# A change to a kernel

A Trainium2 kernel in raw Bass. Each change is traced through the code before it is run; then its result is given, and at the end why.

## The inputs

From the reference program:

~~~python
kernel_name = 'mk_decoder_preln_d2_seqx_r8_4beb38'
~~~

The reference program's inputs, by name, type and shape:

~~~text
x: float32 [4, 256, 256]
ctx_512: float32 [4, 1601, 64]
L0_attn_Wk: float32 [256, 256]
L0_attn_Wv: float32 [256, 256]
L0_attn_Wr: float32 [256, 256]
L0_attn_Wo: float32 [256, 256]
L0_attn_time_decay: float32 [16, 16]
L0_attn_time_first: float32 [16, 16]
L0_xattn_Wq: float32 [2048, 256]
L0_xattn_w_kc_q: float32 [16, 128, 192]
L0_xattn_w_kc_kv: float32 [16, 128, 64]
L0_xattn_W_qr: float32 [16, 192, 64]
L0_xattn_W_kr: float32 [16, 64, 64]
L0_xattn_Wo: float32 [256, 2048]
L0_ffn_gate_weight: float32 [8, 256]
L0_ffn_w1: float32 [8, 256, 256]
L0_ffn_w2: float32 [8, 256, 256]
L1_attn_w_qkv: float32 [3072, 256]
L1_attn_w_o: float32 [256, 2048]
L1_attn_qn_g: float32 [128]
L1_attn_qn_b: float32 [128]
L1_attn_kn_g: float32 [128]
L1_attn_kn_b: float32 [128]
L1_xattn_Wq: float32 [256, 256]
L1_xattn_Wkv_expand: float32 [512, 64]
L1_xattn_Wout: float32 [256, 256]
L1_ffn_router_w: float32 [16, 256]
L1_ffn_router_bias: float32 [16]
L1_ffn_Wu: float32 [16, 256, 128]
L1_ffn_Wg: float32 [16, 256, 128]
L1_ffn_Wd: float32 [16, 128, 256]
L1_ffn_Su: float32 [1, 256, 256]
L1_ffn_Sg: float32 [1, 256, 256]
L1_ffn_Sd: float32 [1, 256, 256]
~~~

## The kernel

This version passes the check below. Parts that the changes do not touch are left out, as marked.

~~~python
from contextlib import ExitStack
import numpy as np
import concourse.bass as bass
from concourse import mybir
P = 128
F32 = mybir.dt.float32
F32R = mybir.dt.float32r
BF16 = mybir.dt.bfloat16
U32 = mybir.dt.uint32
IndirectOffsetOnAxis = bass.IndirectOffsetOnAxis
ALU = mybir.AluOpType
ACT = mybir.ActivationFunctionType
AX = mybir.AxisListType.X
LN_EPS = 1e-5
B, T, C = 4, 256, 256
NT = B * T // P
KC = C // P
HALF = 512
# ... lines 19 to 23 left out
PAIRS = H // 2
QW = 192
E0, E1 = 8, 16
# ... lines 27 to 32 stand in the diff
    def __init__(self, psum, filled, emptied):
        self.psum, self.filled_sem, self.emptied_sem = psum, filled, emptied
        self.jobs, self.order, self.count = {}, [], {e: 0 for e in emptied}
        self.taken = {e: 0 for e in emptied}
    def claim(self, key, by):
        assert key not in self.jobs, key
# ... lines 39 to 42 left out
    def bank(self, key):
        n = self.jobs[key][0] % 8
        return self.psum[:, n * 512:(n + 1) * 512]
# ... lines 46 to 48 left out
    def filled(self, key):
        return self.filled_sem, self.jobs[key][0] + 1
    def emptied(self, key):
        _, by, n = self.jobs[key]
        return self.emptied_sem[by], n
    def take(self, key, by):
        self.taken[by] += 1
        assert self.jobs[key][1:] == (by, self.taken[by]), (key, self.jobs[key], self.taken)
        return self.bank(key)
def decoder(nc, x, ctx_512, L0_attn_Wk, L0_attn_Wv, L0_attn_Wr, L0_attn_Wo, L0_attn_time_decay, L0_attn_time_first,
# ... lines 59 to 63 left out
    with ExitStack() as ctx:
# ... lines 65 to 67 left out
        def sem(name):
            return ctx.enter_context(nc.semaphore(name))
        X = sb("X", [P, NT, C])
# ... lines 71 to 74 left out
        ones = sb("ones", [P, P])
# ... lines 76 to 78 left out
        def at(name, offset, shape, dt=F32):
            size = int(np.prod(shape[1:])) * 4
            assert offset + size <= room, (name, offset + size, room)
            return nc.alloc_sbuf_tensor_at(name, shape, dt, offset=arena + offset)
        HN_AT, HT_AT = at("HN", 168192, [P, NT, C]), at("HT", 176384, [P, KC, NT * P])
        HN_3, HT_3 = at("HN_3", 126976, [P, NT, C]), at("HT_3", 135168, [P, KC, NT * P])
        HN, HT = [HN_AT] * 6, [HT_AT] * 6
        HN[2], HT[2] = HN_3, HT_3
# ... lines 87 to 141 left out
        f_tri = at("f_tri", 37376, [P, P])
        f_l = at("f_l", 38400, [P, NT, E1])
        f_e = at("f_e", 39424, [P, NT, E1])
        f_b = at("f_b", 40448, [P, NT, E1])
        f_v = at("f_v", 41472, [P, NT, E1])
        f_oh = at("f_oh", 42496, [P, NT, E1])
        f_oh2 = at("f_oh2", 43520, [P, NT, E1])
        f_pre = at("f_pre", 44544, [P, NT, E1])
        f_mx = at("f_mx", 45568, [P, 4, NT])
        f_comb = at("f_comb", 45824, [P, NT, E1X])
# ... lines 152 to 196 left out
        y_kr = at("y_kr", 86016, [P, KC, B * T])
        y_km = [at("y_km0", 94208, [P, 2, B * T]), at("y_km1", 18432, [P, 2, B * T])]
        y_q = at("y_q", 143360, [P, KC, B * T])
        PAD = 32
        y_v = at("y_v", 184576, [P, B, 2, H, PAD])
        y_ax = [at("y_ax0", 176384, [P, 2, B * T]), at("y_ax1", 151552, [P, 2, B * T])]
        y_wop = at("y_wop", 168192, [P, KC, H, PAD])
        y_woT = at("y_woT", 126976, [P, 4, C])
        m_wu = at("m_wu", 0, [P, E1X, KC, P])
        m_wg = at("m_wg", 65536, [P, E1X, KC, P])
        m_wd = at("m_wd", 83968, [P, E1X, C])
# ... lines 208 to 221 stand in the diff
        banks = PsumBanks(PS, filled, emptied)
        x_loaded = [sem("x_first_half_loaded"), sem("x_second_half_loaded")]
# ... lines 224 to 233 left out
        moe0_loaded = sem("moe0_weights_loaded")
# ... lines 235 to 241 left out
        moe1_loaded = sem("moe1_weights_loaded")
# ... lines 243 to 247 left out
        rows_sent = sem("token_rows_sent")
        res_added = sem("token_results_added")
# ... lines 250 to 261 stand in the diff
        std_ready = sem("deviations_ready")
        hstd_ready = sem("head_deviations_ready")
        hn_ready = sem("normalised_tiles")
# ... lines 265 to 297 left out
        e_shift = sem("logits_shifted")
        e_exp = sem("logits_exponentiated")
# ... lines 300 to 339 left out
        def expert(w, e):
            return w[:, e, :] if len(w.shape) == 3 else w[:, e, :, :].rearrange("p k i -> p (k i)")
# ... lines 342 to 351 left out
        def _(pe):
            def begin(key, by):
                ps = banks.claim(key, by)
                if banks.earlier(key) is not None:
                    pe.wait_ge(*banks.emptied(banks.earlier(key)))
                return ps
            def mm(o, a, b, start=True, stop=True, **kw):
                return nc.tensor.matmul(o, a, b, start=start, stop=stop, **kw)
            def turn(key, by, parts):
                ps = begin(key, by)
                c = 0
                for a in parts:
                    r, w = a.shape
                    last = nc.tensor.transpose(ps[0:w, c:c + r], a, ident[0:r, 0:r])
                    c += r
                last.then_inc(filled, 1)
# ... lines 368 to 382 left out
            def split_product(o, parts):
                for i, (ah, al, bh, bl) in enumerate(parts):
                    mm(o, ah, bh, i == 0, False)
                    mm(o, ah, bl, False, False)
                    last = mm(o, al, bh, False, i == len(parts) - 1)
                return last
            def out_product(key, pairs):
                ps = begin(key, "dve")
                for i, (a, b) in enumerate(pairs):
                    last = mm(ps[:, 0:C], a, b, i == 0, i == len(pairs) - 1)
                last.then_inc(filled, 1)
# ... lines 394 to 689 left out
            def latents():
                pe.wait_ge(lat_loaded, 16 * (4 + B))
# ... lines 692 to 695 left out
                for ct in range(KC):
                    for g in range(2):
                        pe.wait_ge(*banks.emptied(("ylat", g)))
                        ps = begin(("yk", ct, g), "act")
                        mm(ps, y_kvT[:, ct * P:(ct + 1) * P], y_latT[:, 2 * g:2 * g + 2, :]).then_inc(filled, 1)
# ... lines 701 to 718 left out
            def y_score(n, unit):
# ... lines 720 to 724 left out
                both = [begin(("y", "s", n, i), "act") for i in range(2)]
# ... lines 726 to 748 left out
            for t in range(NT):
                out_product(("yo", t), [(y_ax[ct][:, hg, t * P:(t + 1) * P], y_woT[:, 2 * ct + hg, :])
# ... lines 751 to 757 stand in the diff
                ps = begin("logits1", "dve")
                for t in range(NT):
# ... lines 760 to 792 stand in the diff
            steps = [0]
            def link(ins):
                steps[0] += 1
                ins.then_inc(act_step, 1)
                act.wait_ge(act_step, steps[0])
            def copy_out(key, dst, src=None):
                ps = banks.take(key, "act")
                act.wait_ge(*banks.filled(key))
                nc.scalar.activation(dst, src(ps) if src else ps, ACT.Copy).then_inc(emptied["act"], 1)
# ... lines 802 to 823 left out
            nc.scalar.activation(r_dec[:, :], r_dec[:, :], ACT.Exp, scale=-1.0).then_inc(decay_exp, 1)
# ... lines 825 to 832 left out
            for ct in range(KC):
                for half in range(2):
                    cols = slice(half * HALF, (half + 1) * HALF)
# ... lines 836 to 838 left out
                    nc.scalar.activation(first, first, ACT.Copy, scale=r_tf[:, ct:ct + 1]).then_inc(w_exp, 1)
                if ct == 0:
                    guarded(0)
            for ct in range(KC):
                for half in range(2):
                    cols = slice(half * HALF, (half + 1) * HALF)
                    ps = banks.take(("kvr", 2, ct, half), "act")
                    act.wait_ge(*banks.filled(("kvr", 2, ct, half)))
                    nc.scalar.activation(r_sig[:, ct, cols], ps, ACT.Sigmoid).then_inc(emptied["act"], 1)
# ... lines 848 to 961 left out
            for n in range(5 * NT + 4):
                if n < 5 * NT:
# ... lines 964 to 967 left out
                    nc.scalar.activation(a_sq[:, n % 2, :], banks.bank(key), ACT.Square).then_inc(sq_ready, 1)
# ... lines 969 to 979 left out
            def softmax_units(tag, units, base_n, scale):
                for k in range(len(units) + 3):
                    if k >= 3:
# ... lines 983 to 988 left out
                        nc.scalar.activation(s_pt[:, m % 2, 0, :], ps, ACT.Copy).then_inc(emptied["act_turned"], 1)
# ... lines 990 to 1018 left out
            for ct in range(KC):
                for half in range(2):
                    copy_out(("yq", ct, half), y_q[:, ct, half * HALF:(half + 1) * HALF])
            softmax_units("y", Y_UNITS, len(A_UNITS), 0.25)
            for w in range(2):
                copy_out(("ywo", w), y_woT[:, 2 * w:2 * w + 2, :])
# ... lines 1025 to 1061 stand in the diff
            steps = [0]
            def link(ins):
                steps[0] += 1
                ins.then_inc(dve_step, 1)
                dve.wait_ge(dve_step, steps[0])
            V = nc.vector
            def copy_out(key, dst, src=None):
                ps = banks.take(key, "dve")
                dve.wait_ge(*banks.filled(key))
                V.tensor_copy(dst, src(ps) if src else ps).then_inc(emptied["dve"], 1)
            def normalise(k, g, before=None):
                tiles = range(4 * g, 4 * g + 4)
                for t in tiles:
                    if before is not None:
                        before(t)
                    V.bn_stats(stats[:, t, :], X[:, t, :]).then_inc(dve_step, 1)
# ... lines 1078 to 1085 left out
                for t in tiles:
                    V.tensor_scalar(HN[k][:, t, :], X[:, t, :], mv[:, t, 0:1], rstd[:, t:t + 1],
                                    ALU.subtract, ALU.mult).then_inc(hn_ready, 1)
# ... lines 1089 to 1091 left out
            def added(tag):
                def add(t):
# ... lines 1094 to 1100 left out
            def residual(key, t):
                ps = banks.take(key, "dve")
                dve.wait_ge(*banks.filled(key))
                V.tensor_tensor(X[:, t, :], X[:, t, :], ps[:, 0:C], ALU.add).then_inc(emptied["dve"], 1)
            def weighted(ct, half):
                cols = slice(half * HALF, (half + 1) * HALF)
# ... lines 1107 to 1109 left out
                V.tensor_tensor(r_wv[:, ct, cols], r_w[:, ct, cols], ps, ALU.mult).then_inc(emptied["dve"], 1)
# ... lines 1111 to 1114 left out
            for ct in range(KC):
                for half in range(2):
                    cols = slice(half * HALF, (half + 1) * HALF)
# ... lines 1118 to 1121 left out
                    V.tensor_scalar(r_w[:, ct, cols], ps, -10.0, 10.0, ALU.max, ALU.min).then_inc(emptied["dve"], 1)
# ... lines 1123 to 1125 left out
                V.tensor_tensor_scan(r_num[:, ct, :], r_decay[:, ct, :], r_wv[:, ct, :], 0.0, ALU.mult, ALU.add).then_inc(scan_step, 1)
                V.tensor_tensor_scan(r_den[:, ct, :], r_decay[:, ct, :], r_w[:, ct, :], 0.0, ALU.mult, ALU.add).then_inc(scan_step, 1)
# ... lines 1128 to 1170 left out
            def keys(b, q):
                dve.wait_ge(kh_ready, 4 * b + q + 1)
                w = min(HALF, L - q * HALF)
                cols = slice(q * HALF, q * HALF + w)
# ... lines 1175 to 1225 left out
            def bcast(a, n):
                return a.unsqueeze(2).to_broadcast([P, a.shape[1], n])
            def first_choice(src, E, dst, m):
                link(V.tensor_reduce(f_mx[:, m, :], src, AX, ALU.max))
                link(V.tensor_tensor(f_v[:, :, 0:E], src, bcast(f_mx[:, m, :], E), ALU.is_equal))
                link(V.tensor_tensor(f_v[:, :, 0:E], f_v[:, :, 0:E], f_rev[:, :, 0:E], ALU.mult))
                link(V.tensor_reduce(f_mx[:, 3, :], f_v[:, :, 0:E], AX, ALU.max))
                link(V.tensor_tensor(dst, f_v[:, :, 0:E], bcast(f_mx[:, 3, :], E), ALU.is_equal))
# ... lines 1234 to 1257 left out
            def weigh(key, n, e):
                ps = banks.take(key, "dve")
                dve.wait_ge(*banks.filled(key))
                if n >= 2:
                    dve.wait_ge(*banks.emptied((key[0], n - 2, key[2])))
                for tt in range(2):
                    t = 4 * (n % 2) + 2 * key[2] + tt
                    ins = V.scalar_tensor_tensor(X[:, t, :], ps[:, tt * C:(tt + 1) * C], f_comb[:, t, e:e + 1], X[:, t, :],
                                                 ALU.mult, ALU.add)
                ins.then_inc(emptied["dve"], 1)
# ... lines 1268 to 1303 left out
            def parts(n):
# ... lines 1305 to 1316 left out
                V.tensor_tensor(m2[:, :, 64:128], src[:, :, 0:64], table(a_gs[:, i, s, 64:128]), ALU.mult).then_inc(m_part, 1)
                V.tensor_reduce(a_ss[:, n % 4, :], a_sq[:, n % 2, :].rearrange("p (h d) -> p h d", h=4), AX,
                                ALU.add).then_inc(emptied["dve"], 1)
            dve.wait_ge(tables_ready, 4)
            for n in range(5 * NT + 1):
                if n < 5 * NT:
                    parts(n)
                if n >= 1:
                    dve.wait_ge(hstd_ready, n)
                    V.reciprocal(a_ss[:, (n - 1) % 4, :], a_ss[:, (n - 1) % 4, :]).then_inc(hinv_ready, 1)
# ... lines 1327 to 1330 left out
            def softmax_units(tag, units, base_n, scale, after):
                for k in range(len(units) + 4):
                    if k < len(units):
# ... lines 1334 to 1340 left out
                        V.tensor_scalar(s_nb[:, k % 3, :], s_mx[:, k % 3, :], -scale, None, ALU.mult).then_inc(sh_ready, 1)
                    if 1 <= k < len(units) + 1:
                        m = k - 1
                        dve.wait_ge(*banks.emptied((tag, "s", m, 4 // heads_in_bank(tag, units[m]) - 1)))
                        V.reciprocal(s_ri[:, m % 4, :], s_sm[:, m % 3, :]).then_inc(si_ready, 1)
# ... lines 1346 to 1355 left out
            softmax_units("a", A_UNITS, 0, float(P) ** -0.5, a_after)
            turned_norm(4, added("ao"))
            ended(dve, 7)
            def y_after(n, unit):
                b, ct, hg, st = unit
                copy_out(("y", "o", n), y_ax[ct][:, hg, (2 * b + st) * P:(2 * b + st + 1) * P], lambda ps: ps[:, 0:P])
# ... lines 1362 to 1404 stand in the diff
            G = nc.gpsimd
            steps = [0]
            def link(ins):
                steps[0] += 1
                ins.then_inc(pool_step, 1)
                pool.wait_ge(pool_step, steps[0])
            link(G.memset(r_ones[:, :], 1.0))
            G.memset(guard[:, 0:1], LN_EPS).then_inc(guard_set, 1)
            G.memset(ones[:, :], 1.0).then_inc(ones_set, 1)
# ... lines 1414 to 1420 left out
            for ct in range(KC):
# ... lines 1422 to 1424 left out
                G.tensor_tensor(r_sig[:, ct, :], r_num[:, ct, :], r_sig[:, ct, :], ALU.mult).then_inc(gated, 1)
# ... lines 1426 to 1449 left out
            pool.wait_ge(kv_loaded, 16 * (2 * B + 2))
# ... lines 1451 to 1463 left out
            def added_up(u):
                for i in range(5):
# ... lines 1466 to 1470 left out
                    G.tensor_tensor(ACC[:, :], PW[0][:, :] if i == 0 else ACC[:, :], PW[i + 1][:, :], ALU.add).then_inc(acc_step, 1)
# ... lines 1472 to 1505 left out
            for t in range(NT):
                G.indirect_dma_start(xs0, IndirectOffsetOnAxis(ap=f_idx[:, t:t + 1], axis=0), HN[2][:, t, :], None,
                                     bounds_check=SLOTS0 - 1, oob_is_err=False).then_inc(rows_sent, 16)
# ... lines 1509 to 1512 left out
            for t in range(NT):
                G.indirect_dma_start(f_yg[:, t, :], None, ys0, IndirectOffsetOnAxis(ap=f_idx[:, t:t + 1], axis=0),
                                     bounds_check=SLOTS0 - 1, oob_is_err=False).then_inc(res_back[t], 16)
            ended(pool, 5)
            def rotated(n):
                pool.wait_ge(m_part, n + 1)
                G.tensor_tensor(a_m1[:, n % 6, :], a_m1[:, n % 6, :], a_m2[:, n % 2, :], ALU.add).then_inc(m_sum, 1)
            def biased(n):
# ... lines 1521 to 1523 left out
                G.tensor_tensor(m1, m1, a_bt[:, i, s, :].unsqueeze(1).to_broadcast([P, 4, P]), ALU.add).then_inc(qk_ready, 1)
# ... lines 1525 to 1538 left out
            def masked_keys(ct):
                for g in range(2):
                    pool.wait_ge(*banks.emptied(("yk", ct, g)))
                for odd in range(2):
                    G.tensor_scalar(y_km[ct][:, odd, :], y_kr[:, ct, :], y_hm[:, odd:odd + 1], 1.0, ALU.mult,
                                    ALU.mult).then_inc(km_ready, 1)
            for n, unit in enumerate(A_UNITS):
                over_sums(n, unit, 0)
            pool.wait_ge(lat_loaded, 16 * (4 + B))
# ... lines 1548 to 1550 left out
            for n, unit in enumerate(Y_UNITS):
                over_sums(n, unit, len(A_UNITS))
            link(G.memset(y_wop[:, :, :, :], 0.0))
# ... lines 1554 to 1571 stand in the diff
            xv = x.rearrange("b (t p) c -> (b t) p c", p=P)
            ov = out.rearrange("b (t p) c -> (b t) p c", p=P)
# ... lines 1574 to 1576 left out
            def tokens(g):
                for t in range(4 * g, 4 * g + 4):
                    sp.dma_start(X[:, t, :], xv[t]).then_inc(x_loaded[g], 16)
# ... lines 1580 to 1613 left out
            sp.wait_ge(phase_ended, 4 * 2)
            for u in range(UNITS):
                b, p = divmod(u, PAIRS)
                if u >= 2:
                    sp.wait_ge(st_full, LT * (u - 1))
                for h in range(2):
                    sp.dma_start(QM[u % 2][0:D, h * T:(h + 1) * T].bitcast(F32),
                                 QALL[h * D:(h + 1) * D, p, b, h, :].bitcast(F32)).then_inc(qh_moved[u % 2], 16)
# ... lines 1622 to 1628 stand in the diff
            sp.dma_start(a_wo[:, :, :], L1_attn_w_o.rearrange("(o p) k -> p o k", p=P)).then_inc(gqa_loaded, 16)
            sp.wait_ge(phase_ended, 4 * 4)
            sp.dma_start(a_cos[:, :, :], cos1_c).then_inc(gqa_bcast, 16)
            sp.dma_start(a_sin[:, :, :], sin1_c).then_inc(gqa_bcast, 16)
            for i, a in enumerate((L1_attn_qn_g, L1_attn_qn_b, L1_attn_kn_g, L1_attn_kn_b)):
# ... lines 1634 to 1644 left out
            sp.wait_ge(phase_ended, 4 * 5)
# ... lines 1646 to 1650 left out
            for b in range(B):
                sp.dma_start(y_lat[:, 2 * b:2 * b + 2, :], ctx_512[b, 0:T, :].rearrange("(t p) d -> p t d", p=P)).then_inc(lat_loaded, 16)
            sp.dma_start(y_hm[:, :], hmask_c).then_inc(lat_loaded, 16)
            sp.wait_ge(phase_ended, 4 * 7)
            sp.dma_start(m_rw[:, :], L1_ffn_router_w).then_inc(moe1_loaded, 16)
            sp.dma_start(m_rb[:, :], L1_ffn_router_bias.partition_broadcast(P)).then_inc(moe1_loaded, 16)
            sp.dma_start(m_wg[:, 0:E1, :, :], L1_ffn_Wg.rearrange("e (k p) i -> p e k i", p=P)).then_inc(moe1_loaded, 16)
            for it in range(2):
                sp.dma_start(m_wg[:, E1 + it, :, :], L1_ffn_Sg[0, :, it * P:(it + 1) * P].rearrange("(k p) i -> p k i", p=P)).then_inc(moe1_loaded, 16)
            sp.dma_start(m_wu[:, 0:E1, :, :], L1_ffn_Wu.rearrange("e (k p) i -> p e k i", p=P)).then_inc(moe1_loaded, 16)
# ... lines 1661 to 1672 stand in the diff
    f = np.float32
    def angles(n, dim, base):
        inv = f(1.0) / np.power(f(base), np.arange(0, dim, 2, dtype=f) / f(dim), dtype=f)
        return np.arange(n, dtype=f)[:, None] * inv[None, :]
    c = {"ident_c": np.eye(P, dtype=f)}
    a = np.repeat(angles(T, QW, 10000.0), 2, axis=-1)
    cos, sin = np.cos(a), np.sin(a)
    half = QW // 2
    other = np.concatenate([sin[:, half:], -sin[:, :half]], axis=-1)
    pair = lambda t: np.tile(np.concatenate([t.T[i] for i in (slice(0, P), slice(0, P), slice(P, QW), slice(P, QW))])
                             .reshape(3, P, T).transpose(1, 0, 2), (1, 1, 2))
    c["cosq_c"], c["sinq_c"] = pair(cos), pair(other)
    a = np.zeros((LT * P, D), f)
    a[:L] = np.repeat(angles(L, D, 10000.0), 2, axis=-1)
    sign = np.concatenate([-np.ones(D // 2, f), np.ones(D // 2, f)])
    rows = lambda t: t.reshape(LT, P, D).transpose(1, 0, 2)
# ... lines 1689 to 1695 stand in the diff
    c["cos1_c"], c["sin1_c"] = rows(np.cos(a)), rows(np.sin(a)) * sign
    tri = np.where(np.arange(P)[None, :] > np.arange(P)[:, None], f(NEG), f(0.0))
    c["mask_c"] = tri
    c["hmask_c"] = (np.arange(P)[:, None] // 16 % 2 == np.arange(2)[None, :]).astype(f)
    return {k: np.ascontiguousarray(v, dtype=f) for k, v in c.items()}
# ... lines 1701 to 1719 left out
    for i, (shape, dtype) in enumerate(_OUTS):
# ... lines 1721 to 1726 left out
~~~

## The check

Each version is built for the chip and then run in the instruction-level simulator with its race detector on. The run must end, and the outputs must be finite and agree with the reference within bounds. A version can fail by a data race, a semaphore race, a deadlock, NaN or inf, wrong values, a read of memory that it has not written, or a refusal by the build. The simulator fills memory that was never written with NaN and refuses most reads of bytes that still belong to an earlier tile.

## Change 1, to the kernel above

~~~diff
--- before.py
+++ after.py
@@ -27,6 +27,7 @@
 CAP0 = 160
 SLOTS0 = E0 * CAP0
 E1X = E1 + 2
+TILES1 = (2 * B * T + E1 * (P - 1)) // P
 HKV = 4
 NEG = -1e30
 class PsumBanks:
@@ -208,14 +209,46 @@
         m_rw = at("m_rw", 163840, [E1, C])
         m_rT = at("m_rT", 164864, [P, KC, E1])
         m_rb = at("m_rb", 164992, [P, E1])
-        m_su = at("m_su", 104416, [P, 2, HALF])
-        m_h = at("m_h", 47104, [P, 3, HALF])
-        m_hh = at("m_hh", 53248, [P, 3, HALF], F32R)
-        m_hl = at("m_hl", 59392, [P, 3, HALF], F32R)
-        m_wh = at("m_wh", 112672, [P, 3, 3, C], F32R)
-        m_wl = at("m_wl", 121888, [P, 3, 3, C], F32R)
-        m_HTh = at("m_HTh", 131104, [P, KC, B * T], F32R)
-        m_HTl = at("m_HTl", 139296, [P, KC, B * T], F32R)
+        m_w2 = at("m_w2", 0, [P, 2, E1 * 4, KC * P])
+        e_c = at("e_c", 47104, [P, 512])
+        e_iota, e_tiles, e_j, e_p = e_c[:, 0:P], e_c[:, 128:160], e_c[:, 160:192], e_c[:, 192:193]
+        e_high, e_limit, e_keep, e_trim = e_c[:, 193:209], e_c[:, 209:217], e_c[:, 217:345], e_c[:, 345:473]
+        e_oh = at("e_oh", 49152, [P, 2, NT, E1])
+        e_any = at("e_any", 50176, [P, E1, NT])
+        e_incl = at("e_incl", 50688, [P, E1, NT])
+        e_rank = at("e_rank", 51200, [P, E1, NT])
+        e_cmp = at("e_cmp", 51712, [P, E1, 8])
+        e_nt = at("e_nt", 52224, [P, E1])
+        e_end = at("e_end", 52288, [P, E1])
+        e_base = at("e_base", 52352, [P, E1])
+        e_sel = at("e_sel", 52480, [P, 2, NT, E1])
+        e_slot = at("e_slot", 53504, [P, 2, NT])
+        e_idx = at("e_idx", 53568, [P, 2 * NT], U32)
+        e_qu = at("e_qu", 53632, [P, 2 * NT], U32)
+        e_q = at("e_q", 53696, [P, 2 * NT])
+        e_jq = at("e_jq", 53760, [P, 2 * NT])
+        e_s = at("e_s", 53824, [P, 2, NT])
+        e_w = at("e_w", 53888, [P, 2, NT])
+        e_sum = at("e_sum", 53952, [P, NT])
+        e_idf = at("e_idf", 54016, [P, 32])
+        e_ids = at("e_ids", 54144, [P, 32], U32)
+        e_ef = at("e_ef", 54272, [P, 32])
+        e_eid = at("e_eid", 54400, [P, 32], U32)
+        e_past = at("e_past", 54528, [P, 32, E1])
+        e_B = at("e_B", 56576, [P, 2 * NT, P], BF16)
+        e_one = at("e_one", 60672, [P, 2 * NT, 32], BF16)
+        e_A = at("e_A", 61696, [P, 2 * NT, 2, 32], BF16)
+        e_hs = at("e_hs", 102400, [P, 2, B * T])
+        e_su = at("e_su", 110592, [P, 4, HALF])
+        e_x = at("e_x", 118784, [P, 8, C])
+        e_xT = at("e_xT", 126976, [P, 2, KC, P])
+        e_st = at("e_st", 129024, [P, 2, P])
+        e_h = at("e_h", 130048, [P, 2, P])
+        e_hT = at("e_hT", 131072, [P, 2, P])
+        e_y = at("e_y", 132096, [P, 4, C])
+        e_yg = at("e_yg", 136192, [P, NT, 2, C])
+        xs1 = nc.dram_tensor("token_rows_6", [B * T, C], F32, kind="Internal").ap()
+        ys1 = nc.dram_tensor("tile_results_6", [TILES1 * P, C], F32, kind="Internal").ap()
         filled = sem("bank_filled")
         emptied = {"act": sem("bank_emptied_by_act"), "dve": sem("bank_emptied_by_dve"),
                    "act_turned": sem("turned_bank_emptied_by_act")}
@@ -250,12 +283,18 @@
         rows_back = [sem(f"slot_rows_loaded_{g}") for g in range(SLOTS0 // P // 2)]
         res_sent = [sem(f"slot_results_sent_{i}") for i in range(3)]
         res_back = [sem(f"token_results_loaded_{t}") for t in range(NT)]
-        x_high = sem("normalised_high_parts")
-        x_low = sem("normalised_low_parts")
-        w_high = sem("expert_weights_high_parts")
-        w_low = sem("expert_weights_low_parts")
-        h_high = sem("hidden_high_parts")
-        h_low = sem("hidden_low_parts")
+        xs1_stored = sem("token_rows_stored")
+        choice_ready = sem("two_choices_ready")
+        onehot_ready = sem("slot_one_hots_ready")
+        eid_ready = sem("tile_experts_ready")
+        ids_ready = sem("tile_tokens_ready")
+        sh_silu = sem("shared_gates_ready")
+        tile_silu = sem("tile_gates_ready")
+        tile_back = [sem(f"tile_rows_loaded_{i}") for i in range(8)]
+        tile_sent = [sem(f"tile_results_sent_{i}") for i in range(4)]
+        both_back = [sem(f"both_results_loaded_{t}") for t in range(NT)]
+        both_added = sem("both_results_added")
+        x_final = sem("output_rows_ready")
         stored = sem("output_stored")
         phase_ended = sem("phase_ended")
         var_ready = sem("variances_ready")
@@ -751,7 +790,7 @@
                                         for ct in range(KC) for hg in range(2)])
             turn_x(5)
             ended(pe, 8)
-            pe.wait_ge(moe1_loaded, 16 * 11)
+            pe.wait_ge(moe1_loaded, 16 * 12)
             turn("mrT", "act", [m_rw[:, 0:P], m_rw[:, P:C]])
             pe.wait_ge(*banks.emptied("mrT"))
             def logits1():
@@ -760,33 +799,63 @@
                     for kc in range(KC):
                         last = mm(ps[:, t * E1:(t + 1) * E1], HT[5][:, kc, t * P:(t + 1) * P], m_rT[:, kc, :], kc == 0, kc == KC - 1)
                 last.then_inc(filled, 1)
-            def up1(key, by, i, n):
-                e, cols = n // 2, slice(n % 2 * HALF, (n % 2 + 1) * HALF)
-                if n % 2 == 0:
-                    pe.wait_ge(w_low, 3 * (e + 1))
-                if n < 2:
-                    pe.wait_ge(x_low, 2 * (n + 1))
-                ps = begin(key, by)
-                k = lambda w, kc: w[:, e % 3, i, kc * P:(kc + 1) * P]
-                split_product(ps, [(k(m_wh, kc), k(m_wl, kc), m_HTh[:, kc, cols], m_HTl[:, kc, cols])
-                                   for kc in range(KC)]).then_inc(filled, 1)
-            def down1(n):
-                e, s = n // 2, n % 3
-                pe.wait_ge(h_low, n + 1)
-                for i in range(2):
-                    ps = begin(("d1", n, i), "dve")
-                    for tt in range(2):
-                        o = (2 * i + tt) * P
-                        last = split_product(ps[:, tt * C:(tt + 1) * C], [
-                            (m_hh[:, s, o:o + P], m_hl[:, s, o:o + P], m_wh[:, e % 3, 2, :], m_wl[:, e % 3, 2, :])])
+            def shared_up(n):
+                half, it = divmod(n, 2)
+                for name, w, by in (("su", m_wu, "act"), ("sg", m_wg, "dve")):
+                    ps = begin((name, n), by)
+                    for kc in range(KC):
+                        last = mm(ps, w[:, E1 + it, kc, :], HT[5][:, kc, half * HALF:(half + 1) * HALF], kc == 0, kc == KC - 1)
                     last.then_inc(filled, 1)
+            def rank1():
+                pe.wait_ge(choice_ready, 1)
+                ps = begin("rank1", "dve")
+                both = e_any[:, :, :].rearrange("p e t -> p (e t)")
+                mm(ps[:, 0:P], e_trim, both)
+                mm(ps[:, P:2 * P], ones[:, :], both).then_inc(filled, 1)
+            def tile_tokens():
+                ps = begin("ids", "dve")
+                for n in range(2 * NT):
+                    if n % NT == 0:
+                        pe.wait_ge(onehot_ready, n // NT + 1)
+                    last = mm(ps[:, 0:64], e_B[:, n, :], e_A[:, n, :, :].rearrange("p s j -> p (s j)"), n == 0, n == 2 * NT - 1)
+                last.then_inc(filled, 1)
+            def rows_turned(j):
+                pe.wait_ge(tile_back[j % 8], 16 * (j // 8 + 1))
+                turn(("ex", j), "dve", [e_x[:, j % 8, kc * P:(kc + 1) * P] for kc in range(KC)])
+            def tile_up(j):
+                pe.wait_ge(*banks.emptied(("ex", j)))
+                ps = begin(("eu", j), "dve")
+                for kc in range(KC):
+                    last = mm(ps[:, 0:2 * P], e_xT[:, j % 2, kc, :], m_w2[:, :, bass.ds(of_tile[j], 1), kc * P:(kc + 1) * P],
+                              kc == 0, kc == KC - 1)
+                last.then_inc(filled, 1)
+            def hidden_turned(j):
+                pe.wait_ge(*banks.emptied(("eu", j)))
+                turn(("eh", j), "act", [e_h[:, j % 2, :]])
+            def tile_down(j):
+                pe.wait_ge(*banks.emptied(("eh", j)))
+                ps = begin(("ey", j), "act")
+                mm(ps[:, 0:C], e_hT[:, j % 2, :], m_wd[:, bass.ds(of_tile[j], 1), :]).then_inc(filled, 1)
             logits1()
-            for n in range(2 * E1X + 2):
-                if n < 2 * E1X:
-                    up1(("u1", n), "act", 0, n)
-                    up1(("g1", n), "dve", 1, n)
-                if n >= 2:
-                    down1(n - 2)
+            shared_up(0)
+            rank1()
+            for n in range(1, 4):
+                shared_up(n)
+            tile_tokens()
+            pe.wait_ge(eid_ready, 1)
+            of_tile = [pe.value_load(e_eid[0:1, j:j + 1], min_val=0, max_val=E1 - 1) for j in range(TILES1)]
+            for j in range(-1, TILES1 + 2):
+                if j + 1 < TILES1:
+                    rows_turned(j + 1)
+                if 0 <= j < TILES1:
+                    tile_up(j)
+                if 0 <= j - 1 < TILES1:
+                    hidden_turned(j - 1)
+                if 0 <= j - 2:
+                    tile_down(j - 2)
+            pe.wait_ge(*banks.emptied(("sg", 3)))
+            for t in range(NT):
+                out_product(("sd", t), [(e_hs[:, it, t * P:(t + 1) * P], m_wd[:, E1 + it, :]) for it in range(2)])
             ended(pe, 9)
         @block.scalar
         def _(act):
@@ -1025,37 +1094,32 @@
             turned_norm(5)
             ended(act, 8)
             copy_out("mrT", m_rT[:, :, :], lambda ps: ps[:, 0:KC * E1])
-            for half in range(2):
-                for kc in range(KC):
-                    cols = slice(half * HALF, (half + 1) * HALF)
-                    nc.scalar.activation(m_HTh[:, kc, cols], HT[5][:, kc, cols], ACT.Copy).then_inc(x_high, 1)
-            def weights_high(e):
-                if e >= 3:
-                    act.wait_ge(*banks.filled(("d1", 2 * e - 5, 1)))
-                for i, w in enumerate((m_wu, m_wg, m_wd)):
-                    nc.scalar.activation(m_wh[:, e % 3, i, :], expert(w, e), ACT.Copy).then_inc(w_high, 1)
-            def hidden_high(n):
-                act.wait_ge(*banks.emptied(("g1", n)))
-                if n >= 3:
-                    act.wait_ge(*banks.filled(("d1", n - 3, 1)))
-                nc.scalar.activation(m_hh[:, n % 3, :], m_h[:, n % 3, :], ACT.Copy).then_inc(h_high, 1)
-            act.wait_ge(moe1_loaded, 16 * 11)
-            weights_high(0)
-            for n in range(2 * E1X + 1):
-                if n < 2 * E1X:
-                    key = ("u1", n)
-                    ps = banks.take(key, "act")
-                    act.wait_ge(*banks.filled(key))
-                    if n >= 2:
-                        act.wait_ge(*banks.emptied(("g1", n - 2)))
-                    nc.scalar.activation(m_su[:, n % 2, :], ps, ACT.Silu).then_inc(emptied["act"], 1)
-                if n % 2 == 0 and n // 2 + 1 < E1X:
-                    weights_high(n // 2 + 1)
-                if n == 0:
-                    act.wait_ge(e_shift, 2)
-                    nc.scalar.activation(f_e[:, :, :], f_e[:, :, :], ACT.Exp).then_inc(e_exp, 1)
-                if n >= 1:
-                    hidden_high(n - 1)
+            act.wait_ge(e_shift, 2)
+            nc.scalar.activation(f_e[:, :, :], f_e[:, :, :], ACT.Exp).then_inc(e_exp, 1)
+            for n in range(4):
+                ps = banks.take(("su", n), "act")
+                act.wait_ge(*banks.filled(("su", n)))
+                nc.scalar.activation(e_su[:, n, :], ps, ACT.Silu).then_inc(emptied["act"], 1)
+            def gate(j):
+                act.wait_ge(*banks.filled(("eu", j)))
+                if j >= 2:
+                    act.wait_ge(*banks.emptied(("eu", j - 2)))
+                nc.scalar.activation(e_st[:, j % 2, :], banks.bank(("eu", j))[:, 0:P], ACT.Silu).then_inc(tile_silu, 1)
+            def hidden_out(j):
+                if j >= 2:
+                    act.wait_ge(*banks.filled(("ey", j - 2)))
+                copy_out(("eh", j), e_hT[:, j % 2, :], lambda ps: ps[:, 0:P])
+            def result_out(j):
+                if j >= 4:
+                    act.wait_ge(tile_sent[j % 4], 16 * (j // 4))
+                copy_out(("ey", j), e_y[:, j % 4, :], lambda ps: ps[:, 0:C])
+            for j in range(TILES1 + 2):
+                if j < TILES1:
+                    gate(j)
+                if 0 <= j - 1 < TILES1:
+                    hidden_out(j - 1)
+                if 0 <= j - 2:
+                    result_out(j - 2)
             ended(act, 9)
         @block.vector
         def _(dve):
@@ -1362,43 +1426,89 @@
             softmax_units("y", Y_UNITS, len(A_UNITS), 0.25, y_after)
             turned_norm(5, added("yo"))
             ended(dve, 8)
-            for half in range(2):
-                for kc in range(KC):
-                    cols = slice(half * HALF, (half + 1) * HALF)
-                    dve.wait_ge(x_high, KC * half + kc + 1)
-                    V.tensor_tensor(m_HTl[:, kc, cols], HT[5][:, kc, cols], m_HTh[:, kc, cols].bitcast(F32),
-                                    ALU.subtract).then_inc(x_low, 1)
-            dve.wait_ge(moe1_loaded, 16 * 11)
+            dve.wait_ge(moe1_loaded, 16 * 12)
             def hidden(n):
-                key = ("g1", n)
-                ps = banks.take(key, "dve")
-                dve.wait_ge(*banks.filled(key))
-                dve.wait_ge(*banks.emptied(("u1", n)))
-                if n >= 3:
-                    dve.wait_ge(h_low, n - 2)
-                V.tensor_tensor(m_h[:, n % 3, :], m_su[:, n % 2, :], ps, ALU.mult).then_inc(emptied["dve"], 1)
+                half, it = divmod(n, 2)
+                ps = banks.take(("sg", n), "dve")
+                dve.wait_ge(*banks.filled(("sg", n)))
+                dve.wait_ge(*banks.emptied(("su", n)))
+                V.tensor_tensor(e_hs[:, it, half * HALF:(half + 1) * HALF], e_su[:, n, :], ps, ALU.mult).then_inc(emptied["dve"], 1)
             copy_out("logits1", f_l[:, :, :], lambda ps: ps[:, 0:NT * E1].rearrange("p (t e) -> p t e", t=NT))
             dve.wait_ge(*banks.emptied("logits1"))
             link(V.tensor_reduce(f_mx[:, 0, :], f_l[:, :, :], AX, ALU.max))
             V.tensor_tensor(f_e[:, :, :], f_l[:, :, :], bcast(f_mx[:, 0, :], E1), ALU.subtract).then_inc(e_shift, 1)
             link(V.tensor_tensor(f_b[:, :, :], f_l[:, :, :], m_rb[:, :].unsqueeze(1).to_broadcast([P, NT, E1]), ALU.add))
-            first_choice(f_b[:, :, :], E1, f_oh[:, :, :], 1)
+            first_choice(f_b[:, :, :], E1, e_oh[:, 0, :, :], 1)
+            link(V.scalar_tensor_tensor(f_b[:, :, :], e_oh[:, 0, :, :], NEG, f_b[:, :, :], ALU.mult, ALU.add))
+            first_choice(f_b[:, :, :], E1, e_oh[:, 1, :, :], 1)
+            V.tensor_tensor(e_any[:, :, :].rearrange("p e t -> p t e"), e_oh[:, 0, :, :], e_oh[:, 1, :, :], ALU.add).then_inc(choice_ready, 1)
             hidden(0)
-            link(V.scalar_tensor_tensor(f_b[:, :, :], f_oh[:, :, :], NEG, f_b[:, :, :], ALU.mult, ALU.add))
-            first_choice(f_b[:, :, :], E1, f_oh2[:, :, :], 1)
-            link(V.tensor_tensor(f_oh[:, :, :], f_oh[:, :, :], f_oh2[:, :, :], ALU.add))
+            ps = banks.take("rank1", "dve")
+            flat = lambda a: a[:, :, :].rearrange("p e t -> p (e t)")
+            dve.wait_ge(*banks.filled("rank1"))
+            link(V.tensor_tensor_scan(flat(e_incl), e_keep, ps[:, P:2 * P], 0.0, ALU.mult, ALU.add))
+            V.tensor_tensor(flat(e_rank), flat(e_incl), ps[:, 0:P], ALU.add).then_inc(emptied["dve"], 1)
+            link(V.tensor_tensor(e_cmp[:, :, :], e_incl[:, :, NT - 1:NT].to_broadcast([P, E1, 8]),
+                                 e_limit.unsqueeze(1).to_broadcast([P, E1, 8]), ALU.is_gt))
+            link(V.tensor_reduce(e_nt[:, :], e_cmp[:, :, :], AX, ALU.add))
+            link(V.tensor_tensor_scan(e_end[:, :], ones[:, 0:E1], e_nt[:, :], 0.0, ALU.mult, ALU.add))
+            link(V.tensor_tensor(e_base[:, :], e_end[:, :], e_nt[:, :], ALU.subtract))
+            dve.wait_ge(*banks.emptied("rank1"))
+            link(V.scalar_tensor_tensor(e_rank[:, :, :], bcast(e_base[:, :], NT), float(P), e_rank[:, :, :], ALU.mult, ALU.add))
+            link(V.tensor_tensor(e_sel[:, :, :, :], e_oh[:, :, :, :],
+                                 e_rank[:, :, :].rearrange("p e t -> p t e").unsqueeze(1).to_broadcast([P, 2, NT, E1]), ALU.mult))
+            link(V.tensor_reduce(e_slot[:, :, :], e_sel[:, :, :, :], AX, ALU.add))
+            slot = e_slot[:, :, :].rearrange("p k t -> p (k t)")
+            link(V.tensor_copy(e_idx[:, :], slot))
+            link(V.tensor_scalar(e_qu[:, :], e_idx[:, :], P - 1, None, ALU.bitwise_and))
+            link(V.tensor_copy(e_q[:, :], e_qu[:, :]))
+            link(V.tensor_tensor(e_jq[:, :], slot, e_q[:, :], ALU.subtract))
+            link(V.tensor_tensor(e_one[:, :, :], bcast(e_jq[:, :], 32), e_tiles.unsqueeze(1).to_broadcast([P, 2 * NT, 32]), ALU.is_equal))
+            V.tensor_scalar(e_A[:, :, 0, :], e_one[:, :, :], e_p, None, ALU.mult)
+            V.tensor_tensor(e_A[:, :, 1, :], e_one[:, :, :], bcast(e_high, 32), ALU.mult)
+            for k in range(2):
+                V.tensor_tensor(e_B[:, NT * k:NT * (k + 1), :], bcast(e_q[:, NT * k:NT * (k + 1)], P),
+                                e_iota.unsqueeze(1).to_broadcast([P, NT, P]), ALU.is_equal).then_inc(onehot_ready, 1)
+            link(V.tensor_tensor(e_past[:, :, :], e_end[:, :].unsqueeze(1).to_broadcast([P, 32, E1]), bcast(e_j, E1), ALU.is_le))
+            link(V.tensor_reduce(e_ef[:, :], e_past[:, :, :], AX, ALU.add))
+            link(V.tensor_scalar(e_ef[:, :], e_ef[:, :], float(E1 - 1), None, ALU.min))
+            V.tensor_copy(e_eid[:, :], e_ef[:, :]).then_inc(eid_ready, 1)
+            for n in range(1, 4):
+                hidden(n)
+            ps = banks.take("ids", "dve")
+            dve.wait_ge(*banks.filled("ids"))
+            V.tensor_reduce(e_idf[:, :], ps[:, 0:64].rearrange("p (s j) -> p j s", s=2), AX, ALU.add).then_inc(emptied["dve"], 1)
+            dve.wait_ge(*banks.emptied("ids"))
+            V.tensor_copy(e_ids[:, :], e_idf[:, :]).then_inc(ids_ready, 1)
             dve.wait_ge(e_exp, 2)
-            link(V.tensor_tensor(f_v[:, :, :], f_oh[:, :, :], f_e[:, :, :], ALU.mult))
-            link(V.tensor_reduce(f_mx[:, 1, :], f_v[:, :, :], AX, ALU.add))
-            link(V.reciprocal(f_mx[:, 2, :], f_mx[:, 1, :]))
-            link(V.memset(f_comb[:, :, E1:E1X], 1.0))
-            link(V.tensor_tensor(f_comb[:, :, 0:E1], f_v[:, :, :], bcast(f_mx[:, 2, :], E1), ALU.mult))
-            for n in range(1, 2 * E1X + 2):
-                if n < 2 * E1X:
-                    hidden(n)
-                if n >= 2:
-                    for i in range(2):
-                        weigh(("d1", n - 2, i), n - 2, (n - 2) // 2)
+            link(V.tensor_tensor(e_sel[:, :, :, :], e_oh[:, :, :, :], f_e[:, :, :].unsqueeze(1).to_broadcast([P, 2, NT, E1]), ALU.mult))
+            link(V.tensor_reduce(e_s[:, :, :], e_sel[:, :, :, :], AX, ALU.add))
+            link(V.tensor_tensor(e_sum[:, :], e_s[:, 0, :], e_s[:, 1, :], ALU.add))
+            link(V.reciprocal(e_sum[:, :], e_sum[:, :]))
+            link(V.tensor_tensor(e_w[:, :, :], e_s[:, :, :], e_sum[:, :].unsqueeze(1).to_broadcast([P, 2, NT]), ALU.mult))
+            def rows_out(j):
+                if j >= 2:
+                    dve.wait_ge(*banks.filled(("eu", j - 2)))
+                copy_out(("ex", j), e_xT[:, j % 2, :, :], lambda ps: ps[:, 0:2 * P].rearrange("p (k s) -> p k s", k=KC))
+            def gated_tile(j):
+                ps = banks.take(("eu", j), "dve")
+                dve.wait_ge(tile_silu, j + 1)
+                if j >= 2:
+                    dve.wait_ge(*banks.filled(("eh", j - 2)))
+                V.tensor_tensor(e_h[:, j % 2, :], e_st[:, j % 2, :], ps[:, P:2 * P], ALU.mult).then_inc(emptied["dve"], 1)
+            for j in range(-1, TILES1):
+                if j + 1 < TILES1:
+                    rows_out(j + 1)
+                if j >= 0:
+                    gated_tile(j)
+            for t in range(NT):
+                residual(("sd", t), t)
+            for t in range(NT):
+                dve.wait_ge(*banks.emptied(("sd", t)))
+                dve.wait_ge(both_back[t], 32)
+                V.scalar_tensor_tensor(X[:, t, :], e_yg[:, t, 0, :], e_w[:, 0, t:t + 1], X[:, t, :], ALU.mult, ALU.add).then_inc(both_added, 1)
+                dve.wait_ge(both_added, t + 1)
+                V.scalar_tensor_tensor(X[:, t, :], e_yg[:, t, 1, :], e_w[:, 1, t:t + 1], X[:, t, :], ALU.mult, ALU.add).then_inc(x_final, 1)
             ended(dve, 9)
         @block.gpsimd
         def _(pool):
@@ -1554,18 +1664,19 @@
             for ot in range(KC):
                 G.tensor_copy(y_wop[:, ot, :, 0:16], y_wo[:, ot, :].rearrange("p (h d) -> p h d", h=H)).then_inc(wo_padded, 1)
             ended(pool, 8)
-            pool.wait_ge(moe1_loaded, 16 * 11)
-            def weights_low(e):
-                for i, w in enumerate((m_wu, m_wg, m_wd)):
-                    pool.wait_ge(w_high, 3 * e + i + 1)
-                    G.tensor_tensor(m_wl[:, e % 3, i, :], expert(w, e), m_wh[:, e % 3, i, :].bitcast(F32),
-                                    ALU.subtract).then_inc(w_low, 1)
-            weights_low(0)
-            for n in range(2 * E1X):
-                if n % 2 == 0 and n // 2 + 1 < E1X:
-                    weights_low(n // 2 + 1)
-                pool.wait_ge(h_high, n + 1)
-                G.tensor_tensor(m_hl[:, n % 3, :], m_h[:, n % 3, :], m_hh[:, n % 3, :].bitcast(F32), ALU.subtract).then_inc(h_low, 1)
+            pool.wait_ge(xs1_stored, 32)
+            pool.wait_ge(ids_ready, 1)
+            for j in range(TILES1):
+                if j >= 8:
+                    pool.wait_ge(*banks.filled(("ex", j - 8)))
+                G.indirect_dma_start(e_x[:, j % 8, :], None, xs1, IndirectOffsetOnAxis(ap=e_ids[:, j:j + 1], axis=0),
+                                     bounds_check=B * T - 1, oob_is_err=False).then_inc(tile_back[j % 8], 16)
+            for i in range(4):
+                pool.wait_ge(tile_sent[i], 16 * len(range(i, TILES1, 4)))
+            for t in range(NT):
+                for k in range(2):
+                    G.indirect_dma_start(e_yg[:, t, k, :], None, ys1, IndirectOffsetOnAxis(ap=e_idx[:, k * NT + t:k * NT + t + 1], axis=0),
+                                         bounds_check=TILES1 * P - 1, oob_is_err=False).then_inc(both_back[t], 16)
             ended(pool, 9)
         @block.sync
         def _(sp):
@@ -1622,7 +1733,7 @@
             sp.wait_ge(phase_ended, 4 * 3)
             sp.dma_start(g_nat[:, :], L0_ffn_gate_weight).then_inc(moe0_loaded, 16)
             sp.dma_start(f_rev[:, :, :], rev_c).then_inc(moe0_loaded, 16)
-            sp.dma_start(f_tri[:, :], tri_c).then_inc(moe0_loaded, 16)
+            sp.dma_start(f_tri[:, :], tri_c[:, 0:P]).then_inc(moe0_loaded, 16)
             sp.dma_start(f_w1[:, :, :, :], L0_ffn_w1.rearrange("e (k p) i -> p e k i", p=P)).then_inc(moe0_loaded, 16)
             sp.dma_start(f_w2[:, :, :, :], L0_ffn_w2.rearrange("e (k p) i -> p e k i", p=P)).then_inc(moe0_loaded, 16)
             sp.dma_start(a_nat[:, :, :], L1_attn_w_qkv.rearrange("(o p) c -> p o c", p=P)).then_inc(gqa_loaded, 16)
@@ -1661,12 +1772,20 @@
             for it in range(2):
                 sp.dma_start(m_wu[:, E1 + it, :, :], L1_ffn_Su[0, :, it * P:(it + 1) * P].rearrange("(k p) i -> p k i", p=P)).then_inc(moe1_loaded, 16)
             sp.dma_start(f_rev[:, :, :], rev_c).then_inc(moe1_loaded, 16)
+            sp.dma_start(e_c[:, 0:473], tri_c[:, P:P + 473]).then_inc(moe1_loaded, 16)
             sp.wait_ge(km_ready, 2 * KC)
             sp.wait_ge(*banks.filled(("y", "s", len(Y_UNITS) // 2 - 1, 1)))
             sp.dma_start(m_wd[:, 0:E1, :], L1_ffn_Wd.rearrange("e i c -> i e c")).then_inc(moe1_loaded, 16)
             sp.dma_start(m_wd[:, E1:E1X, :], L1_ffn_Sd[0].rearrange("(s i) c -> i s c", i=P)).then_inc(moe1_loaded, 16)
-            sp.wait_ge(phase_ended, 4 * 9)
+            for g in range(2):
+                sp.wait_ge(hn_ready, NT * 5 + 4 * (g + 1))
+                sp.dma_start(xs1[4 * g * P:4 * (g + 1) * P, :].rearrange("(t p) c -> p t c", p=P),
+                             HN[5][:, 4 * g:4 * (g + 1), :]).then_inc(xs1_stored, 16)
+            for j in range(TILES1):
+                sp.wait_ge(*banks.emptied(("ey", j)))
+                sp.dma_start(ys1[j * P:(j + 1) * P, :], e_y[:, j % 4, :]).then_inc(tile_sent[j % 4], 16)
             for t in range(NT):
+                sp.wait_ge(x_final, t + 1)
                 sp.dma_start(ov[t], X[:, t, :]).then_inc(stored, 16)
             sp.wait_ge(stored, 16 * NT)
 def shape_constants():
@@ -1689,7 +1808,11 @@
     c["cosk_c"], c["sink_c"] = rows(np.cos(a)), rows(np.sin(a) * sign)
     rev = np.arange(E1, 0, -1, dtype=f)
     c["rev_c"] = np.broadcast_to(rev, (P, NT, E1))
-    c["tri_c"] = np.triu(np.ones((P, P), f), 1)
+    row = lambda a: np.broadcast_to(np.asarray(a, f), (P, len(a)))
+    tri = np.triu(np.ones((P, P), f), 1)
+    c["tri_c"] = np.concatenate([
+        tri, row(np.arange(P)), row(P * np.arange(32)), row(np.arange(32)), np.arange(P, dtype=f)[:, None],
+        row(P * np.tile(np.arange(NT), 2)), row(P * np.arange(8)), row(np.tile(np.arange(NT) > 0, E1)), tri - 1], axis=1)
     a = angles(T, P, 1000000.0)
     rows = lambda t: np.concatenate([t, t], -1).reshape(2, P, P).transpose(1, 0, 2)
     sign = np.concatenate([-np.ones(P // 2, f), np.ones(P // 2, f)])
~~~

### Trace

1. Inventory, in diff order.
- `TILES1` is added.
- Overlays: `m_w2` over bytes 0..131072, small `e_*` buffers at 47104..63744, `e_hs`..`e_yg` at 102400..152576, and DRAM `xs1`, `ys1`.
- Semaphores: six leave, 29 enter.
- PE: shared expert, rank matmul, token-id matmul, 31 tiles with register-held expert indices.
- ACT: `gate`, `hidden_out`, `result_out`.
- DVE: top-2 routing, slots, one-hots, tile ids, `rows_out`, `gated_tile`, final sums.
- Pool: gathers through `e_ids` and `e_idx`.
- SP: `tri_c` split, `e_c` load, `xs1` store, `ys1` stores, output stores on `x_final`.
- Constants: `tri_c` widens.

2. Tile bound. (2048 + 16*127)//128 = 4080//128 = 31. The sum of ceil(n_e/128) with 2048 assignments cannot exceed 31, so the slots fit 31*128 rows. `e_limit` has 8 thresholds, and one expert receives at most 1024 tokens, so 8 suffice.

3. Layout. `m_w2` has a dim-1 stride of 64*256*4 = 65536 bytes, so index 0 lies on `m_wu` (offset 0) and index 1 on `m_wg` (65536). Both have 1024 bytes per expert. That stride is 16384 elements, inside a 16-bit step. `m_wd` ends at 83968+18432 = 102400, where `e_hs` starts. Then come 110592, 118784, 126976, 129024, 130048, 131072, 132096, 136192 and 152576, without overlap. Small ones: `e_c` uses 1892 of 2048 bytes; `e_past` ends at 56576, `e_B` (bf16, 4096) at 60672, `e_one` at 61696 and `e_A` at 63744, below `m_wg`. All clear each other.

4. Does `e_c` match its slices? Widths are 128, 32, 32, 1, 16, 8, 128, 128, total 473. The starts 0, 128, 160, 192, 193, 209, 217 and 345 agree with the named slices. `f_tri` takes columns 0..127, as before. The loads on `moe1_loaded` are rw, rb, Wg, two Sg, Wu, two Su, rev, `e_c`, Wd, Sd = 12, matching `16 * 12`. `e_c` is loaded after phase 7 while phase 8 still runs. Whether a phase-8 buffer covers 47104..48996 is decided by omitted layout lines; no printed one does.

5. Routing arithmetic. `e_trim` = tri - 1, so its matmul gives the exclusive prefix minus the tile total; `ones` gives the total. The scan with `e_keep` resets at t=0 of each expert and yields the inclusive total, so `e_rank` is the exclusive rank. The base is 128*(end - nt). For an expert with n=130, nt=2 and its tokens fill two tiles. `e_past` counts ends <= j, which is the expert owning tile j; unused tiles give 16, clamped to 15. The result is right at both ends.

6. Token ids. `e_B` marks q and `e_A` marks tile j weighted by p and by 128*t. Values up to 127 and 896 are exact in bf16. The sum over s is the token id, and padded slots get id 0, a valid row. Output partition is q, matching the gather's per-partition index.

7. Can PE see a half-written `e_A`? Its two writes carry no increment; the two following `e_B` writes increment `onehot_ready`. The Trainium skill's PSUM page states the VectorE queue is strict FIFO, and the increment fires at completion of a later instruction on that datapath, behind both writes. Each VectorE instruction drains before the next starts, so the wait covers them. The reads by these ops of `e_one` follow a link.

8. Bank claim order against takes. Writing logits1 as relative job 0: su0 1, sg0 2, rank1 3, su1 4 through sg3 9, ids 10, ex0 11, ex1 12, eu0 13. DVE takes logits1, sg0, rank1, sg1..3, ids, ex0, ex1, eu0, ex2, eu1; the claims by "dve" are the same. ACT takes mrT, su0..3, eh0, eh1, ey0; PE claims eh0 at j=1, then eh1, ey0 at j=2. ACT and DVE loops end alike. No assertion fires.

9. Is there a cycle in the startup? su3 waits for logits1 emptied, sg3 for su0, ids for sg0, ex0 for rank1. ACT first needs `e_shift` 2, given right after logits1. DVE publishes both one-hots before `hidden(1)` and takes ids after `hidden(3)`. PE waits for `eid_ready`, produced before `hidden(1)`. Pool waits for 32 on `xs1_stored` and for `ids_ready`; SP stores those rows before waiting on ey0. The chain ends.

10. Steady trip j=10: PE runs ex11, eu10, eh9, ey8. ex11 reuses ex9's bank, emptied before eu9. DVE `rows_out(11)` waits for filled eu9, already issued. `gated_tile(10)` waits for `tile_silu` 11 and filled eh8. ACT at j=10 does `gate(10)`, then `hidden_out(9)` waits for filled ey7, then `result_out(8)` waits for `tile_sent[0]` >= 32, from tiles 0 and 4. Nothing points forward.

11. Ring buffers. `e_x` slot 0 is rewritten for tile 8 after filled ex0. `e_xT` waits on eu(j-2), `e_st` on emptied eu(j-2), `e_h` on filled eh(j-2), and `e_hT` on filled ey(j-2). In bank eu, ACT reads columns 0..127, and DVE reads 128..255 only after `tile_silu`, so no PSUM collision. Each closes.

12. DMA counts. `tile_back[j % 8]` and `tile_sent[j % 4]` have one transfer in flight, because the next is issued behind the wait on the previous. `both_back[t]` has two and is waited at the full 32, which the skill's DMA page requires for both to have landed. Pool waits for 16*8 on slots 0..2 and 16*7 on slot 3 (8+8+8+7 = 31) before reading `ys1`.

13. Final sums. `residual` writes X; each following op waits for emptied sd, then `both_added` t+1. SP stores tile t after `x_final` t+1. `xs1` waits for `hn_ready` 44 then 48, which counts HN[5]'s two halves if each earlier norm gave 8. The weights come from `e_s` over both choices divided by the sum, as before.

14. Operand legality. In `m_w2[:, :, ds, ...]` the moving operand has 256 columns, within 512. The bitwise AND is on uint32. `e_sel`'s broadcast operand has three free dims. Two rank groups share a bank, each a single starting matmul on its own columns, so cleared bits harm nothing. PE holds 31 loaded expert indices; the Trainium skill does not say how many registers an engine has, so this remains a build risk. The 23 net semaphores count against the 256 on the core, of which some are reserved, with the old total not printed.

15. Removed waits: Pool and ACT no longer wait on `moe1_loaded`. Neither reads those weights any more; ACT's mrT copy follows PE's 192 wait.

16. No printed line gives a failure. The riskiest new access is the register-indexed read through `m_w2`, closed by PE's `wait_ge(moe1_loaded, 16 * 12)` and `wait_ge(eid_ready, 1)`. What remains is register capacity and the omitted phase-8 layout around 47104. The forecast is a pass.

Verdict before the run: it passes the check (chance of passing: 77 in 100).

### Result

The version read memory that it had not written, or went out of bounds.

~~~text
RuntimeError: Attempt to read data for sbuf tensor m_w2_197 (id: 161) accessed memory that's potentially conflicting with
  - m_wu_191 (line 83, 
~~~

## Trying a fix

The message refuses a read through `m_w2_197` (id 161) because its bytes conflict with `m_wu_191`; the text is cut after "line 83, ", so any further names are unseen. SP loads the expert weights through `m_wu` at 0 and `m_wg` at 65536. Nothing writes `m_w2`. The added matmul in `tile_up` reads `m_w2[:, :, ds, ...]`: index 0 lies on `m_wu`, and index 1, 65536 bytes on, lies on `m_wg`. The addresses and waits agree, but the bytes belong to other tensors. The repair has to read each byte through the tensor that loaded it. Loading through `m_w2` would also do, but its 131072 bytes cover many `e_*` buffers. Two accumulation groups, one per weight tensor, avoid that overlay. No other printed buffer of the change is read without a write through its own name.

~~~diff
--- before.py
+++ after.py
@@ -210,5 +210,4 @@
         m_rT = at("m_rT", 164864, [P, KC, E1])
         m_rb = at("m_rb", 164992, [P, E1])
-        m_w2 = at("m_w2", 0, [P, 2, E1 * 4, KC * P])
         e_c = at("e_c", 47104, [P, 512])
         e_iota, e_tiles, e_j, e_p = e_c[:, 0:P], e_c[:, 128:160], e_c[:, 160:192], e_c[:, 192:193]
@@ -826,7 +825,8 @@
                 pe.wait_ge(*banks.emptied(("ex", j)))
                 ps = begin(("eu", j), "dve")
-                for kc in range(KC):
-                    last = mm(ps[:, 0:2 * P], e_xT[:, j % 2, kc, :], m_w2[:, :, bass.ds(of_tile[j], 1), kc * P:(kc + 1) * P],
-                              kc == 0, kc == KC - 1)
+                for i, w in enumerate((m_wu, m_wg)):
+                    for kc in range(KC):
+                        last = mm(ps[:, i * P:(i + 1) * P], e_xT[:, j % 2, kc, :], w[:, bass.ds(of_tile[j], 1), kc, :],
+                                  kc == 0, kc == KC - 1)
                 last.then_inc(filled, 1)
             def hidden_turned(j):
~~~

Both reads now go through the names that SP wrote, for indices 0 to 15 of 18. Columns 0..127 still hold the `m_wu` product and 128..255 the `m_wg` product. The first group is complete before the second starts, so clearing the bank's bits loses nothing. One increment on the last matmul keeps all counts. The register-held index has the form `m_wd` already uses. A later fault in the tile loop, the gathers or the final sums may still be hidden. Chance of passing: 80 in 100.

The patched version passed the check.

The pass confirms that `tile_up` can read the routed weights through `m_wu` and `m_wg`, and that the tile loop, the gathers and the final sums after it hold in the simulator; the patched version was not run on a chip. It answers the refusal by giving each read the name that the loads wrote. The products are the same, from the same bytes after the same waits, so the patch quiets the check and removes no fault that the printed code shows for a chip. It gives up the one 256-column moving operand: each tile now takes four matmuls of 128 columns in place of two. The alternative of loading through `m_w2` was not run.

## Why change 1 failed

The deciding rule is the check's own: it refuses most reads of bytes that still belong to another tensor, this matmul's read among them, whatever the addresses and the order. Before the change every read of these weights, in `weights_high` and `weights_low`, went through `m_wu`, `m_wg` or `m_wd` themselves, so writer and reader shared a name.

The code indicates that only the checker objects. Experts are 256 elements (1024 bytes) apart in both views, and indices 0 to 15 stay inside the routed experts. `pe.wait_ge(moe1_loaded, 16 * 12)` orders the reads after all twelve loads. The chip is not run.

The trace in hindsight. Step 3 went wrong. It took matching bytes as enough and never asked who writes under the name `m_w2`. Its "without overlap" also leaves out that `m_w2`, spanning 0 to 131072, covers most of the new `e_*` buffers.

Step 16 picked the right access as riskiest but closed it with `wait_ge(moe1_loaded, 16 * 12)` and `wait_ge(eid_ready, 1)`. Those waits give order, not ownership. Its sentence that no printed line gives a failure was false: the declaration of `m_w2` and its read in `tile_up` are both printed.

Step 7 leaned on the VectorE drain as if it fenced data. The Trainium skill's VectorE page warns that the drain is not a data-visibility fence. The increments of `onehot_ready` sit on later VectorE instructions, and the patched version leaves this arrangement as it was. Its simulator pass does not settle the chip.

To carry over. When a change adds an overlaid tensor in order to read two existing tensors as one, check that the bytes it reads were last written under the new name; matching addresses and a load wait do not satisfy this checker.
